# A change to a kernel

A Trainium2 kernel in Tile for eight cores. Each change is traced through the code before it is run; then its result is given, and at the end why.

## The inputs

From the reference program:

~~~python
kernel_name = 'mk_conv_seq_d2_conv_nchw512_f4ee38'
~~~

The reference program's inputs, by name, type and shape, before any split over the cores:

~~~text
x: bfloat16 [8, 512, 32, 32]
L0_conv_gn_weight: bfloat16 [512]
L0_conv_gn_bias: bfloat16 [512]
L0_conv_w_qkv: bfloat16 [1536, 512]
L0_conv_b_qkv: bfloat16 [1536]
L0_conv_w_proj: bfloat16 [512, 512]
L0_conv_b_proj: bfloat16 [512]
L1_conv_gamma: bfloat16 [512]
L1_conv_beta: bfloat16 [512]
L1_conv_q_w: bfloat16 [512, 512]
L1_conv_q_b: bfloat16 [512]
L1_conv_k_w: bfloat16 [512, 512]
L1_conv_k_b: bfloat16 [512]
L1_conv_v_w: bfloat16 [512, 512]
L1_conv_v_b: bfloat16 [512]
L1_conv_p_w: bfloat16 [512, 512]
L1_conv_p_b: bfloat16 [512]
~~~

## The kernel

This version passes the check below.

~~~python
from collections import deque
from contextlib import ExitStack
from concourse import bass, mybir
from concourse.libnrt import PhysicalAddress, logical_to_physical_core_id
from concourse.kernels.custom_comms.operand import get_peer_info
ET = mybir.EngineType
AF = mybir.ActivationFunctionType
OP = mybir.AluOpType
BF = mybir.dt.bfloat16
F32 = mybir.dt.float32
I32 = mybir.dt.int32
T = 1024
C = 512
LIM_LO = 2.0 ** -40
LIM_HI = 2.0 ** 40
def input_shard_spec():
    eight = ("core_a", "core_b", "hbm")
    return {"x": (eight, None, None, None), "L0_conv_w_proj": (eight, None), "L1_conv_k_w": (None, eight), "L1_conv_p_w": (eight, None)}
def make_identity(nc, t):
    nc.gpsimd.memset(t, 1.0)
    nc.gpsimd.affine_select(out=t, in_=t, pattern=[[-1, 128]], compare_op=OP.is_equal, fill=0.0, base=0, channel_multiplier=1)
def make_blocks(nc, t, size, value):
    n = 128 // size
    v = t.rearrange("p (g i) -> p g i", i=size)
    nc.gpsimd.memset(t, value)
    nc.gpsimd.affine_select(out=v, in_=v, pattern=[[-size, n], [0, size]], compare_op=OP.is_ge, fill=0.0, base=0, channel_multiplier=1)
    nc.gpsimd.affine_select(out=v, in_=v, pattern=[[size, n], [0, size]], compare_op=OP.is_ge, fill=0.0, base=size - 1, channel_multiplier=-1)
def kernel(tc, ins, outs):
    nc = tc.nc
    out = outs[0]
    ov = out.rearrange("b (ct p) h w -> p b ct (h w)", p=128)
    x_d = ins["x"].rearrange("b (ct p) h w -> p (b ct) (h w)", p=128)
    CH = 256
    NCH = T // CH
    with ExitStack() as es:
        const = es.enter_context(tc.tile_pool(name="const", bufs=1))
        work = es.enter_context(tc.tile_pool(name="work", bufs=1))
        pp = es.enter_context(tc.tile_pool(name="pp", bufs=4))
        pc = es.enter_context(tc.tile_pool(name="pc", bufs=2))
        small = es.enter_context(tc.tile_pool(name="small", bufs=4))
        psS = es.enter_context(tc.tile_pool(name="psS", bufs=3, space=bass.MemoryType.PSUM))
        psM = es.enter_context(tc.tile_pool(name="psM", bufs=2, space=bass.MemoryType.PSUM))
        es.enter_context(tc.manual_schedule(engines={ET.PE, ET.DVE, ET.Activation}))
        x = work.tile([128, 4, T], BF, name="x")
        for ct in range(4):
            (nc.sync if ct % 2 == 0 else nc.scalar).dma_start(out=x[:, ct], in_=x_d[:, ct])
        bq = ins["L0_conv_b_qkv"].rearrange("(hp h2 three j) -> three hp h2 j", h2=2, three=3, j=64)
        GW, GB, BQ, BP, GAM, BET, QB, VB2, PB, BV = range(10)
        names = {GW: "L0_conv_gn_weight", GB: "L0_conv_gn_bias", BP: "L0_conv_b_proj", GAM: "L1_conv_gamma", BET: "L1_conv_beta",
                 QB: "L1_conv_q_b", VB2: "L1_conv_v_b", PB: "L1_conv_p_b"}
        rows_a = const.tile([12, 128], BF, name="rows_a")
        rows_b = const.tile([28, 128], BF, name="rows_b")
        def load_vec(eng, i):
            dst = rows_a[4 * i:4 * i + 4, :] if i < 3 else rows_b[4 * i - 12:4 * i - 8, :]
            if i in names:
                eng.dma_start(out=dst, in_=ins[names[i]].rearrange("(a b) -> a b", b=128))
            else:
                eng.dma_start(out=dst.rearrange("a (h2 j) -> a h2 j", h2=2), in_=bq[0 if i == BQ else 2])
        load_vec(nc.sync, GW)
        load_vec(nc.sync, GB)
        load_vec(nc.sync, BQ)
        wr = work.tile([128, 4, C], BF, name="wr")
        nc.sync.dma_start(out=wr[:], in_=ins["L0_conv_w_qkv"].rearrange("(h x) c -> x h c", x=192)[0:128, 0:4])
        own = work.tile([128, C], BF, name="own")
        ownp = work.tile([64, C], BF, name="ownp")
        pid = nc.sync.partition_id()
        wown = ins["L0_conv_w_qkv"]
        nc.sync.dma_start(out=own[0:64], in_=wown[bass.ds(pid * 192 + 128, 64), :])
        nc.sync.dma_start(out=own[64:128], in_=wown[bass.ds((pid // 2) * 192 + (pid % 2) * 64 + 768, 64), :])
        nc.sync.dma_start(out=ownp[:], in_=ins["L0_conv_w_proj"][:, :])
        warm = const.tile([128, 512], BF, name="warm")
        nc.vector.memset(warm[:], 0.0)
        warmx = const.tile([128, 1], F32, name="warmx")
        nc.scalar.activation(warmx[:], warm[:, 0:1], AF.Exp)
        ident = const.tile([128, 128], BF, name="ident")
        make_identity(nc, ident[:])
        m16 = const.tile([128, 128], F32, name="m16")
        make_blocks(nc, m16[:], 16, 1.0 / 16)
        mhalf = const.tile([128, 4], F32, name="mhalf")
        nc.gpsimd.memset(mhalf[:], -0.5)
        m64 = const.tile([128, 128], F32, name="m64")
        make_blocks(nc, m64[:], 64, 1.0 / 64 / T)
        ones = const.tile([128, 128], BF, name="ones")
        nc.gpsimd.memset(ones[:], 1.0)
        mine = const.tile([128, 640], BF, name="mine")
        nc.gpsimd.memset(mine[:, 512:640], 0.0)
        vt = [work.tile([128, 8, 65], BF, name=f"vt{i}") for i in range(8)]
        for sb in range(8):
            nc.gpsimd.memset(vt[sb][:, :, 64:65], 1.0)
        def spin(n):
            ps = psS.tile([128, 512], F32, tag="S", name="spin")
            for i in range(n):
                nc.tensor.matmul(ps[:], lhsT=warm[:, 0:128], rhs=warm[:], start=True, stop=True)
        mine_a = work.tile([128, 4, 192], BF, name="mine_a", tag="r_L1_conv_q_w")
        every_a = work.tile([128, 8, 4 * 192], BF, name="every_a")
        ea = every_a[:].rearrange("p r (ct i) -> p r ct i", i=192)
        wT = [work.tile([128, 4, C], BF, name=f"wT{k}") for k in range(2)]
        wpT = work.tile([128, 4, C], BF, name="wpT")
        def flip_w(hp):
            ps = psS.tile([128, 2, 4, 128], BF, tag="S", name="tps")
            for e in range(2):
                for ct in range(4):
                    nc.tensor.transpose(ps[:, e, ct], wr[:, 2 * hp + e, ct * 128:(ct + 1) * 128], ident[:])
            def evac():
                for k in range(2):
                    nc.scalar.copy(wT[k][:, :, hp * 128:hp * 128 + 128].rearrange("p ct (e j) -> p e ct j", e=2), ps[:, :, :, 64 * k:64 * k + 64])
            return evac
        def flip_own():
            ps = psS.tile([128, 4, 192], BF, tag="S", name="ops")
            for ct in range(4):
                nc.tensor.transpose(ps[:, ct, 0:128], own[:, ct * 128:(ct + 1) * 128], ident[:])
                nc.tensor.transpose(ps[:, ct, 128:192], ownp[:, ct * 128:(ct + 1) * 128], ident[:64, :64])
            nc.scalar.copy(mine_a[:], ps[:])
        def gather_a():
            with tc.collective(replica_groups=[list(range(8))], shared_outs=[every_a[:]], sems=1) as cg:
                cg.remote_dma_broadcast_einops(every_a[:], mine_a[:].rearrange("p a b -> p (a b)"), remote_sem=cg.sems[0], repeat="R p f -> S p R f")
                cg.wait_inc(cg.sems[0], 16, acquire=[every_a[:]])
            for k in range(2):
                nc.gpsimd.tensor_copy(wT[k][:, :, 256:512].rearrange("p ct (h i) -> p ct h i", h=4),
                                      ea.rearrange("p (h k) ct i -> p k ct h i", k=2)[:, k, :, :, 64:128])
            nc.gpsimd.tensor_copy(wpT[:].rearrange("p ct (r i) -> p ct r i", r=8), ea[:, :, :, 128:192].rearrange("p r ct i -> p ct r i"))
        def affine(st, w, b):
            g = psM.tile([128, 4, 2], F32, tag="m", name="gps")
            gf = g[:].rearrange("p a b -> p (a b)")
            nc.tensor.matmul(gf, lhsT=m16[:], rhs=st[:].rearrange("p a b -> p (a b)"), start=True, stop=True)
            nc.tensor.transpose(vps[:], rows_a[:], ident[:12, :12])
            var = small.tile([128, 4], F32, name="var")
            gs = small.tile([128, 4, 2], F32, name="gs")
            nc.vector.tensor_copy(gs[:], g[:])
            nc.vector.tensor_tensor(var[:], gs[:, :, 0], gs[:, :, 0], OP.mult)
            nc.vector.tensor_tensor(var[:], gs[:, :, 1], var[:], OP.subtract)
            rs = small.tile([128, 4], F32, name="rs")
            nc.vector.tensor_scalar(var[:], in0=var[:], scalar1=0.0, scalar2=1e-5, op0=OP.max, op1=OP.add)
            nc.gpsimd.tensor_tensor(rs[:], var[:], mhalf[:, 0:4], OP.pow)
            late()
            flip_own()
            spin(4)
            nc.vector.tensor_copy(va[:].rearrange("p a b -> p (a b)"), vps[:])
            a = small.tile([128, 4], F32, name="a_g1")
            d = small.tile([128, 4], F32, name="d_g1")
            mw = small.tile([128, 4], F32, name="mw")
            nc.vector.tensor_tensor(mw[:], gs[:, :, 0], w, OP.mult)
            nc.vector.tensor_tensor(a[:], rs[:], w, OP.mult)
            nc.vector.tensor_tensor(d[:], rs[:], mw[:], OP.mult)
            nc.vector.tensor_tensor(d[:], b, d[:], OP.subtract)
            return a, d
        st1 = const.tile([128, 4, 2], F32, name="st1")
        junk = work.tile([128, T], BF, name="junk")
        va = const.tile([128, 3, 4], F32, name="va")
        vps = psM.tile([128, 12], BF, tag="m", name="vps")
        nc.scalar.activation(junk[:], x[:, 1], AF.Identity, scale=1.0 / T, accum_out=st1[:, 1, 0:1])
        nc.scalar.activation(junk[:], x[:, 1], AF.Square, scale=1.0 / 32, accum_out=st1[:, 1, 1:2])
        half3 = small.tile([128, 2], F32, name="half3")
        nc.scalar.activation(junk[:, 0:512], x[:, 3, 0:512], AF.Identity, scale=1.0 / T, accum_out=half3[:, 0:1])
        nc.scalar.activation(junk[:, 0:512], x[:, 3, 0:512], AF.Square, scale=1.0 / 32, accum_out=half3[:, 1:2])
        bs = {ct: small.tile([128, 2, 6], F32, name=f"bs{ct}") for ct in (0, 2, 3)}
        ag = {ct: small.tile([128, 2], F32, name=f"ag{ct}") for ct in (0, 2, 3)}
        m2 = small.tile([128, 1], F32, name="m2")
        def bn(ct, k):
            nc.vector.bn_stats(bs[ct][:, k], x[:, ct, k * 512:(k + 1) * 512])
        def agg(ct):
            nc.vector.bn_aggr(ag[ct][:], bs[ct][:].rearrange("p a b -> p (a b)"))
        def moments(ct):
            nc.vector.tensor_copy(st1[:, ct, 0:1], ag[ct][:, 0:1])
            nc.vector.scalar_tensor_tensor(st1[:, ct, 1:2], in0=ag[ct][:, 0:1], scalar=ag[ct][:, 0:1], in1=ag[ct][:, 1:2], op0=OP.mult, op1=OP.add)
        bn(0, 0)
        bn(0, 1)
        bn(2, 0)
        agg(0)
        bn(2, 1)
        moments(0)
        nc.vector.bn_stats(bs[3][:, 0], x[:, 3, 512:1024])
        agg(2)
        nc.vector.bn_aggr(ag[3][:], bs[3][:, 0])
        moments(2)
        nc.vector.scalar_tensor_tensor(m2[:], in0=ag[3][:, 0:1], scalar=ag[3][:, 0:1], in1=ag[3][:, 1:2], op0=OP.mult, op1=OP.add)
        nc.vector.scalar_tensor_tensor(st1[:, 3, 0:1], in0=ag[3][:, 0:1], scalar=0.5, in1=half3[:, 0:1], op0=OP.mult, op1=OP.add)
        nc.vector.scalar_tensor_tensor(st1[:, 3, 1:2], in0=m2[:], scalar=0.5, in1=half3[:, 1:2], op0=OP.mult, op1=OP.add)
        spin(12)
        flip_w(0)()
        late = flip_w(1)
        a1, d1 = affine(st1, va[:, GW], va[:, GB])
        gather_a()
        wks = work.tile([128, 4, 64], BF, name="wks")
        wps = work.tile([64, C], BF, name="wps")
        def load_w(name):
            t = work.tile([128, 4, C], BF, name="r_" + name)
            nc.sync.dma_start(out=t[:], in_=ins[name].rearrange("(ot p) c -> p ot c", p=128))
            return t
        for i in (BET, GAM, QB, VB2, BV, BP, PB):
            load_vec(nc.sync, i)
        w_qr = load_w("L1_conv_q_w")
        nc.sync.dma_start(out=wks[:], in_=ins["L1_conv_k_w"].rearrange("(ot p) c -> p ot c", p=128))
        nc.sync.dma_start(out=wps[:], in_=ins["L1_conv_p_w"][:, :])
        w_vr = load_w("L1_conv_v_w")
        h = work.tile([128, 4, T], BF, name="h")
        for th in range(2):
            cols = slice(th * 512, (th + 1) * 512)
            for ct in range(3):
                nc.vector.tensor_scalar(h[:, ct, cols], in0=x[:, ct, cols], scalar1=a1[:, ct:ct + 1], scalar2=d1[:, ct:ct + 1], op0=OP.mult, op1=OP.add)
            nc.scalar.activation(h[:, 3, cols], x[:, 3, cols], AF.Identity, scale=a1[:, 3:4], bias=d1[:, 3:4])
        q = [work.tile([128, T], BF, name=f"q{i}") for i in range(4)]
        k_ = [work.tile([128, T], BF, name=f"k{i}") for i in range(4)]
        aT = work.tile([128, 8, C], BF, name="aT")
        a_ = work.tile([128, 4, T], BF, name="a_")
        rall = const.tile([128, 72], F32, name="rall")
        rl0 = rall[:, 0:64].rearrange("p (a b) -> p a b", b=4)
        rl1 = rall[:, 64:72].rearrange("p (a b) -> p a b", b=2)
        rls = []
        def g_qk(hp, w, th):
            dst = (q if w == 0 else k_)[hp]
            ps = psM.tile([128, 512], F32, tag="m", name="qps")
            for ct in range(4):
                nc.tensor.matmul(ps[:], lhsT=wT[w][:, ct, hp * 128:(hp + 1) * 128], rhs=h[:, ct, th * 512:(th + 1) * 512], start=ct == 0, stop=ct == 3)
                if ct < 3:
                    yield
            if w == 1 and hp == 0:
                nc.scalar.copy(dst[:, th * 512:(th + 1) * 512], ps[:])
            elif w == 1:
                nc.vector.tensor_copy(dst[:, th * 512:(th + 1) * 512], ps[:])
            else:
                nc.vector.tensor_scalar(dst[:, th * 512:(th + 1) * 512], in0=ps[:], scalar1=va[:, BQ, hp:hp + 1], scalar2=None, op0=OP.add)
        def g_v(sb):
            ps = psM.tile([128, 512], F32, tag="m", name="vps2")
            for ct in range(4):
                nc.tensor.matmul(ps[:], lhsT=h[:, ct, sb * 128:(sb + 1) * 128], rhs=ea[:, :, ct, 0:64], start=ct == 0, stop=ct == 3)
                if ct < 3:
                    yield
            nc.vector.tensor_copy(vt[sb][:, :, 0:64], ps[:].rearrange("p (a b) -> p a b", b=64))
        def score(g):
            hp, th, sb = g // 16, g % 16 // 8, g % 8
            if g % 8 == 0:
                P[hp, th] = pp.tile([128, 2, 8, 512], BF, tag="P", name="P")
            S = psS.tile([128, 2, 512], F32, tag="S", name="S")
            for e in range(2):
                nc.tensor.matmul(S[:, e], lhsT=k_[hp][64 * e:64 * e + 64, sb * 128:(sb + 1) * 128],
                                 rhs=q[hp][64 * e:64 * e + 64, th * 512:(th + 1) * 512], start=True, stop=True)
            nc.scalar.activation(P[hp, th][:, :, sb], S[:], AF.Exp, scale=0.125)
        def g_av(hp, e, half):
            head = 2 * hp + e
            ps = psM.tile([128, 4, 65], F32, tag="m", name="avps")
            for i in range(4):
                for sb in range(8):
                    nc.tensor.matmul(ps[:, i], lhsT=P[hp, half][:, e, sb, i * 128:(i + 1) * 128], rhs=vt[sb][:, head], start=sb == 0, stop=sb == 7)
                if i < 3:
                    yield
            r = rl0[:, 2 * head + half]
            nc.vector.reciprocal(r, ps[:, :, 64])
            nc.vector.tensor_tensor(aT[:, half * 4:half * 4 + 4, head * 64:head * 64 + 64], ps[:, :, 0:64],
                                    r.unsqueeze(2).broadcast_to([128, 4, 64]), OP.mult)
        P = {}
        qk_half = lambda *a: list(g_qk(*a))
        v_proj = lambda *a: list(g_v(*a))
        attend = lambda *a: list(g_av(*a))
        def flip(hp, half, act=False):
            tp = psM.tile([128, 512], BF, tag="m", name="atp")
            for i in range(4):
                nc.tensor.transpose(tp[:, i * 128:(i + 1) * 128], aT[:, half * 4 + i, hp * 128:(hp + 1) * 128], ident[:])
            (nc.scalar.copy if act else nc.vector.tensor_copy)(a_[:, hp, half * 512:(half + 1) * 512], tp[:])
        every = work.tile([128, 8, 640], BF, name="every")
        M_t = work.tile([128, 4, C], BF, name="M", tag="wr")
        M = [M_t[:, 0:2], M_t[:, 2:4]]
        brow = const.tile([1, 2, C], BF, name="brow")
        vec = const.tile([128, 7, 4], F32, name="vec")
        vecb = const.tile([128, 7, 4], BF, name="vecb")
        raw = const.tile([128, 2, 4, 64], BF, name="raw")
        wpsT = const.tile([128, 4, 64], BF, name="wpsT")
        def vectors():
            ps = psM.tile([128, 28], BF, tag="m", name="vps2")
            nc.tensor.transpose(ps[:], rows_b[:], ident[:28, :28])
            nc.vector.tensor_copy(vec[:].rearrange("p a b -> p (a b)"), ps[:])
            nc.vector.tensor_copy(vecb[:].rearrange("p a b -> p (a b)"), ps[:])
        def col(i):
            return vec[:, i - 3]
        def colb(i, ct):
            return vecb[:, i - 3, ct:ct + 1]
        def flip_p():
            ps = psM.tile([128, 4, 64], BF, tag="m", name="pps")
            for mt in range(4):
                nc.tensor.transpose(ps[:, mt], wps[:, mt * 128:(mt + 1) * 128], ident[:64, :64])
            nc.vector.tensor_copy(wpsT[:], ps[:])
        def g_fold(i, l, r):
            ps = psM.tile([128, 4, 64], F32, tag="m", name="fps")
            for cb in range(4):
                for ot in range(4):
                    nc.tensor.matmul(ps[:, cb], lhsT=l[:, ot, cb * 128:(cb + 1) * 128], rhs=r[:, ot], start=ot == 0, stop=ot == 3)
                if cb % 2 == 0:
                    yield
            nc.vector.tensor_copy(raw[:, i], ps[:])
            nc.vector.tensor_tensor(mine[:, 256 * i:256 * i + 256].rearrange("p (a b) -> p a b", b=64), ps[:],
                                    col(GAM).unsqueeze(2).broadcast_to([128, 4, 64]), OP.mult)
        def fold_bias():
            ps = psM.tile([1, 2, 64], F32, tag="m", name="rps")
            for i, (b, w) in enumerate(((QB, wks), (VB2, wpsT))):
                for ct in range(4):
                    nc.tensor.matmul(ps[:, i], lhsT=colb(b, ct), rhs=w[:, ct], start=ct == 0, stop=False)
                for ct in range(4):
                    nc.tensor.matmul(ps[:, i], lhsT=colb(BET, ct), rhs=raw[:, i, ct], start=False, stop=ct == 3)
            nc.vector.tensor_copy(mine[0:1, 512:640], ps[:].rearrange("p a b -> p (a b)"))
        def gather():
            with tc.collective(replica_groups=[list(range(8))], shared_outs=[every[:]], sems=1) as cg:
                cg.remote_dma_broadcast_einops(every[:], mine[:], remote_sem=cg.sems[0], repeat="R p f -> S p R f")
                cg.wait_inc(cg.sems[0], 16, acquire=[every[:]])
        b0 = const.tile([128, 4], F32, name="b0")
        b1 = const.tile([128, 4], F32, name="b1")
        ub = const.tile([128, 4], F32, name="ub")
        def carried():
            ps = psM.tile([128, 4], F32, tag="m", name="bps")
            for ob in range(4):
                for ct in range(4):
                    nc.tensor.matmul(ps[:, ob:ob + 1], lhsT=wpT[:, ct, ob * 128:(ob + 1) * 128], rhs=colb(BV, ct), start=ct == 0, stop=ct == 3)
            nc.vector.tensor_tensor(b0[:], ps[:], col(BP), OP.add)
        def spread():
            for i in range(2):
                nc.gpsimd.tensor_copy(M[i][:].rearrange("p ct (r i) -> p r ct i", i=64), every[:, :, 128 * i:128 * i + 128].rearrange("p r (ct i) -> p r ct i", i=64))
            nc.gpsimd.tensor_copy(brow[:].rearrange("p b (r i) -> p r b i", i=64), every[0:1, :, 512:640].rearrange("p r (b i) -> p r b i", i=64))
        def gathered_bias():
            ps = psM.tile([128, 2, 4], F32, tag="m", name="gbps")
            for i in range(2):
                for cb in range(4):
                    nc.tensor.matmul(ps[:, i, cb:cb + 1], lhsT=brow[:, i, cb * 128:(cb + 1) * 128], rhs=ones[0:1, 0:1], start=True, stop=True)
            nc.vector.tensor_tensor(ub[:], ps[:, 0], col(GAM), OP.mult)
            nc.vector.tensor_tensor(b1[:], ps[:, 1], col(PB), OP.add)
        for w in range(2):
            qk_half(0, w, 0)
        qk_half(0, 1, 1)
        qk = lambda *a: ("b", lambda: g_qk(*a))
        vp = lambda sb: ("b", lambda: g_v(sb))
        av = lambda *a: ("b", lambda: g_av(*a))
        fd = lambda *a: ("b", lambda: g_fold(*a))
        fl = lambda hp, half: ("s", lambda: flip(hp, half))
        def publish():
            fold_bias()
            gather()
            spread()
        order = deque([
            qk(0, 0, 1), vp(0), vp(1), vp(2), vp(3), vp(4), qk(1, 0, 0), qk(1, 1, 0), vp(5), qk(1, 1, 1), vp(6), vp(7), qk(1, 0, 1),
            av(0, 0, 0), av(0, 1, 0), qk(2, 0, 0), qk(2, 1, 0), av(0, 0, 1), fl(0, 0), av(0, 1, 1), qk(2, 1, 1),
            av(1, 0, 0), fl(0, 1), qk(2, 0, 1), av(1, 1, 0), av(1, 0, 1), fl(1, 0), qk(3, 0, 0), qk(3, 1, 0), av(1, 1, 1), qk(3, 1, 1), ("s", vectors),
            av(2, 0, 0), fl(1, 1), qk(3, 0, 1), av(2, 1, 0), ("s", flip_p), av(2, 0, 1), fd(0, w_qr, wks), fl(2, 0), av(2, 1, 1), fd(1, w_vr, wpsT), fl(2, 1),
            av(3, 0, 0), ("s", publish), av(3, 1, 0), ("s", carried)])
        smalls, state = deque(), dict(now=None, done=0, fresh=True)
        def step():
            while state["now"] is None:
                if not order:
                    return False
                kind, f = order.popleft()
                if kind == "s":
                    smalls.append(f)
                else:
                    state.update(now=f(), done=0)
            if next(state["now"], 0) is None:
                state["done"] += 1
            else:
                state.update(now=None, fresh=False)
            return True
        quota, spent = 0.0, 0
        total = 4 * sum(kind == "b" for kind, _ in order)
        for g0 in range(0, 64, 3):
            for g in range(g0, min(g0 + 3, 64)):
                score(g)
                quota += 70 / 30 if g < 30 else (total - 70) / 34
            state["fresh"] = True
            while spent < quota and step():
                spent += 1
                if smalls and state["now"] is not None and (state["done"] == 3 or state["fresh"] and state["done"] <= 2):
                    smalls.popleft()()
        while step() or smalls:
            while smalls:
                smalls.popleft()()
        x1 = work.tile([128, 4, T], BF, name="x1")
        xb = work.tile([128, 4, T], BF, name="xb", tag="x")
        h2 = work.tile([128, 4, T], BF, name="h2", tag="h")
        u = work.tile([128, 4, T], BF, name="u", tag="aT")
        sAB = const.tile([128, 4, 2, 2], F32, name="sAB")
        pr = {}
        added = {(1, 1), (2, 1), (3, 1)}
        def proj(ob, th, cts, addx=False):
            if (ob, th) not in pr:
                if (ob, th) == (1, 1):
                    pr[ob, th] = psM.tile([128, 512], F32, tag="m", name="pps")[:]
                elif th:
                    pr[ob, th] = psS.tile([128, 512], F32, tag="S", name="pps")[:]
                else:
                    both = psS.tile([128, 2, 512], F32, tag="S", name="pps")
                    pr[ob, th], pr[ob + 1, th] = both[:, 0], both[:, 1]
            cols = slice(th * 512, (th + 1) * 512)
            if addx:
                nc.tensor.matmul(pr[ob, th], lhsT=ident[:], rhs=x[:, ob, cols], start=True, stop=False)
            for ct in cts:
                nc.tensor.matmul(pr[ob, th], lhsT=wpT[:, ct, ob * 128:(ob + 1) * 128], rhs=a_[:, ct, cols], start=ct == 0 and (ob, th) not in added, stop=ct == 3)
        def finish0(ob, th, mode=0):
            cols = slice(th * 512, (th + 1) * 512)
            sa, sb = sAB[:, ob, th, 0:1], sAB[:, ob, th, 1:2]
            if mode == 2:
                nc.scalar.activation(x1[:, ob, cols], pr[ob, th], AF.Identity, bias=b0[:, ob:ob + 1], accum_out=sa)
                nc.scalar.activation(junk[:, cols], pr[ob, th], AF.Square, bias=b0[:, ob:ob + 1], accum_out=sb)
                return
            nc.vector.scalar_tensor_tensor(x1[:, ob, cols], in0=pr[ob, th], scalar=b0[:, ob:ob + 1], in1=x[:, ob, cols], op0=OP.add, op1=OP.add, accum_out=sa)
            if mode == 1:
                nc.vector.scalar_tensor_tensor(junk[:, 0:512], in0=x1[:, ob, cols], scalar=1.0, in1=x1[:, ob, cols], op0=OP.mult, op1=OP.mult, accum_out=sb)
            else:
                nc.scalar.activation(junk[:, cols], x1[:, ob, cols], AF.Square, accum_out=sb)
        rs2 = {}
        def stats2(o):
            g = psM.tile([128, 2, 2], F32, tag="m", name="gps2")
            for th in range(2):
                nc.tensor.matmul(g[:], lhsT=m64[:], rhs=sAB[:, o:o + 2, th], start=th == 0, stop=th == 1)
            gs = small.tile([128, 2, 2], F32, name="gs2")
            nc.vector.tensor_copy(gs[:], g[:])
            var = small.tile([128, 2], F32, name="var2")
            nc.vector.tensor_tensor(var[:], gs[:, :, 0], gs[:, :, 0], OP.mult)
            nc.vector.tensor_tensor(var[:], gs[:, :, 1], var[:], OP.subtract)
            rs = small.tile([128, 2], F32, name="rs2")
            nc.vector.tensor_scalar(var[:], in0=var[:], scalar1=0.0, scalar2=1e-5, op0=OP.max, op1=OP.add)
            nc.gpsimd.tensor_tensor(rs[:], var[:], mhalf[:, 0:2], OP.pow)
            for i in range(2):
                rs2[o + i] = gs[:, i, 0:1], rs[:, i:i + 1]
        def apply2(ob):
            m, rs = rs2[ob]
            for th in range(2):
                cols = slice(th * 512, (th + 1) * 512)
                nc.vector.tensor_scalar(h2[:, ob, cols], in0=x1[:, ob, cols], scalar1=m, scalar2=rs, op0=OP.subtract, op1=OP.mult)
        for ob in range(2):
            proj(ob, 0, (0, 1, 2))
        flip(3, 0)
        attend(3, 0, 1)
        proj(0, 0, (3,))
        proj(1, 0, (3,))
        finish0(0, 0)
        finish0(1, 0)
        attend(3, 1, 1)
        proj(2, 0, (0, 1, 2, 3))
        proj(3, 0, (0, 1, 2, 3))
        flip(3, 1, act=True)
        finish0(2, 0)
        finish0(3, 0)
        proj(1, 1, (0, 1, 2), addx=True)
        proj(0, 1, (0, 1, 2))
        proj(1, 1, (3,))
        proj(0, 1, (3,))
        finish0(0, 1, 1)
        finish0(1, 1, 2)
        proj(2, 1, (0, 1, 2, 3), addx=True)
        stats2(0)
        finish0(2, 1, 2)
        proj(3, 1, (0, 1, 2, 3), addx=True)
        finish0(3, 1, 2)
        gathered_bias()
        spin(2)
        apply2(0)
        apply2(1)
        ut = {}
        def u_part(cb, th, cts):
            if (cb, th) not in ut:
                if cb < 3:
                    if (cb, 0) not in ut:
                        both = psS.tile([128, T], F32, tag="S", name="ups")
                        ut[cb, 0], ut[cb, 1] = both[:, 0:512], both[:, 512:1024]
                else:
                    ut[cb, th] = psM.tile([128, 512], F32, tag="m", name="ups2")[:]
            for ct in cts:
                nc.tensor.matmul(ut[cb, th], lhsT=M[ct // 2][:, ct % 2, cb * 128:(cb + 1) * 128], rhs=h2[:, ct, th * 512:(th + 1) * 512], start=ct == 0, stop=ct == 3)
        def u_all(cbs, cts):
            for cb in cbs:
                for th in range(2):
                    u_part(cb, th, cts)
        def u_out(cb, th, eng):
            cols = slice(th * 512, (th + 1) * 512)
            if eng == 0:
                nc.scalar.activation(u[:, cb, cols], ut[cb, th], AF.Identity, bias=ub[:, cb:cb + 1], scale=col(GAM)[:, cb:cb + 1])
            else:
                nc.vector.tensor_scalar(u[:, cb, cols], in0=ut[cb, th], scalar1=col(GAM)[:, cb:cb + 1], scalar2=ub[:, cb:cb + 1], op0=OP.mult, op1=OP.add)
        u_all((0, 1, 2), (0,))
        stats2(2)
        u_all((0, 1, 2), (1,))
        apply2(2)
        u_all((3,), (0, 1))
        apply2(3)
        u_all((0, 1, 2, 3), (2,))
        for cb in (3, 0, 1, 2):
            for th in range(2):
                u_part(cb, th, (3,))
            for th in range(2):
                u_out(cb, th, th)
        vn = [work.tile([128, C], BF, name=f"vn{i}", tag=f"vt{i}") for i in range(8)]
        def vn_proj(sb):
            ps = psM.tile([128, 512], F32, tag="m", name="nps")
            for ct in range(4):
                nc.tensor.matmul(ps[:], lhsT=h2[:, ct, sb * 128:(sb + 1) * 128], rhs=every[:, :, 256 + ct * 64:320 + ct * 64], start=ct == 0, stop=ct == 3)
            if sb % 2:
                nc.vector.tensor_copy(vn[sb][:], ps[:])
            else:
                nc.scalar.copy(vn[sb][:], ps[:])
        scale2 = float(C) ** -0.5
        grp = T // CH
        def scores1(ci, Pc, sg):
            S = psS.tile([128, grp, CH], F32, tag="S", name="S1")
            for i in range(grp):
                sb = sg * grp + i
                for ct in range(4):
                    nc.tensor.matmul(S[:, i], lhsT=h2[:, ct, sb * 128:(sb + 1) * 128], rhs=u[:, ct, ci * CH:(ci + 1) * CH], start=ct == 0, stop=ct == 3)
            nc.scalar.activation(Pc[:, sg * grp:(sg + 1) * grp], S[:], AF.Exp, scale=scale2)
        recv = [pp.tile([128, 8, 4, CH], BF, tag="P", name="recv") for _ in range(NCH)]
        flag = const.tile([1, 8], I32, name="flag")
        flags = const.tile([1, 8, 8], I32, name="flags")
        nc.gpsimd.memset(flag[:], 0)
        ccs = ExitStack()
        cc = ccs.enter_context(tc.collective(replica_groups=[list(range(8))], shared_outs=[r[:] for r in recv] + [flags[:]], sems=2 * NCH + 4))
        ys = [work.tile([128, 4, CH], BF, name=f"y{ci}", tag=f"q{ci}") for ci in range(NCH)]
        def send(ci):
            cols = slice(ci * CH, (ci + 1) * CH)
            rv = recv[ci]
            y = ys[ci]
            last = ci + 1 == NCH
            groups = [(ob, ob + 1) for ob in range(4)] if last else [(0, 2), (2, 3), (3, 4)] if ci + 2 == NCH else [(0, 2), (2, 4)]
            s0 = 2 * ci + last
            for arm in tc.SwitchCoreId([ET.Pool, ET.SP], n=128):
                rank = arm.logical % 8
                PA = lambda l: PhysicalAddress.from_phys(logical_to_physical_core_id(l, arm.node_id_4), node_id=arm.node_id_4)
                dst = PA(arm.logical - rank)
                if rank:
                    p = get_peer_info(arm.pa, dst)
                    for i, (o0, o1) in enumerate(groups):
                        cc.remote_dma(rv[:, rank, o0:o1], y[:, o0:o1], remote_sem=cc.sems[s0 + i], pid=p.peer_pid, routing_id=p.peer_routing_id, dma_engine_mask=p.peer_dma_mask)
                else:
                    if ci == 0:
                        cc.wait_entry_barrier(synchronizes=[])
                    tot = sum(get_peer_info(PA(arm.logical + j), dst).peer_dma_mask.bit_count() for j in range(1, 8))
                    for i, (o0, o1) in enumerate(groups):
                        if not last or i == 0:
                            for a, b in groups if last else [(o0, o1)]:
                                nc.sync.dma_start(out=ov[:, 0, a:b, cols], in_=y[:, a:b])
                        cc.wait_inc(cc.sems[s0 + i], tot, acquire=[rv[:, :, o0:o1]])
                        for ob in range(o0, o1):
                            nc.sync.dma_start(out=ov[:, 1:8, ob, cols], in_=rv[:, 1:8, ob])
        def rowsum1(Pc):
            lp = psS.tile([128, 2], F32, tag="S", name="lps")
            for i in range(2):
                for sb in range(8):
                    nc.tensor.matmul(lp[:, i:i + 1], lhsT=Pc[:, sb, i * 128:(i + 1) * 128], rhs=ones[:, 0:1], start=sb == 0, stop=sb == 7)
            r = rl1[:, len(rls)]
            rls.append(r)
            nc.vector.reciprocal(r, lp[:])
            dg = small.tile([128, 2, 128], BF, name="dg", bufs=2)
            for i in range(2):
                nc.vector.tensor_scalar(dg[:, i], in0=ident[:], scalar1=r[:, i:i + 1], scalar2=None, op0=OP.mult)
            return dg
        def spread1(dg):
            ps = psS.tile([128, CH], F32, tag="S", name="rbps")
            nc.tensor.matmul(ps[:], lhsT=ones[:], rhs=dg[:].rearrange("p a b -> p (a b)"), start=True, stop=True)
            rl = small.tile([128, CH], F32, name="rl", bufs=2)
            nc.scalar.copy(rl[:], ps[:])
            return rl
        def raise_flag():
            hi = small.tile([128, 1], F32, name="hi")
            nc.vector.tensor_reduce(hi[:], rall[:], axis=mybir.AxisListType.X, op=OP.max)
            lo = small.tile([128, 1], F32, name="lo")
            nc.vector.tensor_reduce(lo[:], rall[:], axis=mybir.AxisListType.X, op=OP.min)
            ok = small.tile([128, 1], F32, name="ok")
            nc.vector.tensor_scalar(ok[:], in0=lo[:], scalar1=LIM_LO, scalar2=None, op0=OP.is_ge)
            nc.vector.scalar_tensor_tensor(ok[:], in0=hi[:], scalar=LIM_HI, in1=ok[:], op0=OP.is_le, op1=OP.mult)
            bad = small.tile([128, 1], BF, name="bad")
            nc.vector.tensor_scalar(bad[:], in0=ok[:], scalar1=-1.0, scalar2=1.0, op0=OP.mult, op1=OP.add)
            return bad
        def send_flag(bad):
            ps = psS.tile([1, 1], F32, tag="S", name="badps")
            nc.tensor.matmul(ps[:], lhsT=bad[:], rhs=ones[:, 0:1], start=True, stop=True)
            nc.vector.tensor_copy(flag[:, 0:1], ps[:])
        def attend1(ci, Pc, rl, ob, mid=None):
            ps = psM.tile([128, CH], F32, tag="m", name="ops")
            for sb in range(8):
                nc.tensor.matmul(ps[:], lhsT=vn[sb][:, ob * 128:(ob + 1) * 128], rhs=Pc[:, sb], start=sb == 0, stop=sb == 7)
            if mid is not None:
                rl = spread1(mid)
            tmp = small.tile([128, CH], BF, name="tmp")
            nc.vector.tensor_tensor(tmp[:], ps[:], rl[:], OP.mult)
            nc.vector.tensor_tensor(ys[ci][:, ob], tmp[:], xb[:, ob, ci * CH:(ci + 1) * CH], OP.add)
            return rl
        Pc = [pc.tile([128, 8, CH], BF, tag="Pc", name="Pc")]
        for sb in range(4):
            vn_proj(sb)
        scores1(0, Pc[0], 0)
        scores1(0, Pc[0], 1)
        vn_proj(4)
        vn_proj(5)
        dg = rowsum1(Pc[0])
        vn_proj(6)
        vn_proj(7)
        rl = spread1(dg)
        for ob in range(4):
            nc.vector.tensor_scalar(xb[:, ob], in0=x1[:, ob], scalar1=b1[:, ob:ob + 1], scalar2=None, op0=OP.add)
        for ci in range(NCH):
            more = ci + 1 < NCH
            if more:
                Pc.append(pc.tile([128, 8, CH], BF, tag="Pc", name="Pc"))
                if ci + 2 < NCH:
                    scores1(ci + 1, Pc[ci + 1], 0)
            rl = attend1(ci, Pc[ci], rl, 0, None if more else dg)
            attend1(ci, Pc[ci], rl, 1)
            if ci + 2 == NCH:
                scores1(ci + 1, Pc[ci + 1], 0)
            if not more:
                send_flag(bad)
            if more and ci + 2 < NCH:
                scores1(ci + 1, Pc[ci + 1], 1)
            attend1(ci, Pc[ci], rl, 2)
            if ci + 2 == NCH:
                scores1(ci + 1, Pc[ci + 1], 1)
            elif more:
                dg = rowsum1(Pc[ci + 1])
            attend1(ci, Pc[ci], rl, 3)
            if ci + 2 == NCH:
                dg = rowsum1(Pc[ci + 1])
            elif more:
                rl = spread1(dg)
            if ci + 2 == NCH:
                bad = raise_flag()
            send(ci)
        cc.remote_dma_broadcast_einops(flags[:], flag[:], remote_sem=cc.sems[2 * NCH + 3], repeat="R p f -> S p R f")
        cc.wait_inc(cc.sems[2 * NCH + 3], 16, acquire=[flags[:]])
        ccs.close()
        anybad = const.tile([1, 1], I32, name="anybad")
        nc.vector.tensor_reduce(anybad[:], flags[:].rearrange("p a b -> p (a b)"), axis=mybir.AxisListType.X, op=OP.max)
        def softmax_rows(S, scale):
            Sf = S[:].rearrange("p a b -> p (a b)")
            nm = small.tile([128, 1], F32, name="nm")
            nc.vector.tensor_reduce(nm[:], Sf, axis=mybir.AxisListType.X, op=OP.max)
            nc.vector.tensor_scalar(nm[:], in0=nm[:], scalar1=-scale, scalar2=None, op0=OP.mult)
            Pn = pc.tile([128, 8, 128], BF, tag="Pc", name="Pn")
            l = small.tile([128, 1], F32, name="lrow")
            nc.scalar.activation(Pn[:].rearrange("p a b -> p (a b)"), Sf, AF.Exp, scale=scale, bias=nm[:], accum_out=l[:])
            nc.vector.reciprocal(l[:], l[:])
            nc.vector.tensor_scalar(Pn[:], in0=Pn[:], scalar1=l[:], scalar2=None, op0=OP.mult)
            tp = psM.tile([128, 8, 128], BF, tag="m", name="ptp")
            for sb in range(8):
                nc.tensor.transpose(tp[:, sb], Pn[:, sb], ident[:])
            PT = pc.tile([128, 8, 128], BF, tag="Pc", name="PT")
            nc.vector.tensor_copy(PT[:], tp[:])
            return PT
        v = nc.values_load(anybad[0:1, 0:1], min_val=0, max_val=128)
        with tc.If(v > 0):
            x = work.tile([128, 4, T], BF, name="x", tag="x")
            h = work.tile([128, 4, T], BF, name="h", tag="h")
            for ct in range(4):
                nc.sync.dma_start(out=x[:, ct], in_=x_d[:, ct])
                nc.vector.tensor_scalar(h[:, ct], in0=x[:, ct], scalar1=a1[:, ct:ct + 1], scalar2=d1[:, ct:ct + 1], op0=OP.mult, op1=OP.add)
            q = [work.tile([128, T], BF, name=f"q{i}", tag=f"q{i}") for i in range(4)]
            k_ = [work.tile([128, T], BF, name=f"k{i}", tag=f"k{i}") for i in range(4)]
            vt = [work.tile([128, 8, 65], BF, name=f"vt{i}", tag=f"vt{i}") for i in range(8)]
            aT = work.tile([128, 8, C], BF, name="aT", tag="aT")
            for hp in range(4):
                for w in range(2):
                    for th in range(2):
                        qk_half(hp, w, th)
            for sb in range(8):
                v_proj(sb)
            for hp in range(4):
                for tb in range(8):
                    for e in range(2):
                        S = psS.tile([128, 2, 512], F32, tag="S", name="Sf")
                        for th in range(2):
                            nc.tensor.matmul(S[:, th], lhsT=q[hp][64 * e:64 * e + 64, tb * 128:(tb + 1) * 128],
                                             rhs=k_[hp][64 * e:64 * e + 64, th * 512:(th + 1) * 512], start=True, stop=True)
                        PT = softmax_rows(S, 0.125)
                        ps = psM.tile([128, 64], F32, tag="m", name="afps")
                        head = 2 * hp + e
                        for sb in range(8):
                            nc.tensor.matmul(ps[:], lhsT=PT[:, sb], rhs=vt[sb][:, head, 0:64], start=sb == 0, stop=sb == 7)
                        nc.vector.tensor_copy(aT[:, tb, head * 64:head * 64 + 64], ps[:])
                for half in range(2):
                    flip(hp, half)
            pr.clear()
            added.clear()
            for th in range(2):
                for ob in range(4):
                    proj(ob, th, (0, 1, 2, 3))
                    finish0(ob, th)
            h2 = work.tile([128, 4, T], BF, name="h2", tag="h")
            u = work.tile([128, 4, T], BF, name="u", tag="aT")
            xb = work.tile([128, 4, T], BF, name="xb", tag="x")
            vn = [work.tile([128, C], BF, name=f"vn{i}", tag=f"vt{i}") for i in range(8)]
            for o in (0, 2):
                stats2(o)
                for ob in (o, o + 1):
                    apply2(ob)
                    nc.vector.tensor_scalar(xb[:, ob], in0=x1[:, ob], scalar1=b1[:, ob:ob + 1], scalar2=None, op0=OP.add)
            ut.clear()
            for cb in range(4):
                for th in range(2):
                    u_part(cb, th, (0, 1, 2, 3))
                for th in range(2):
                    u_out(cb, th, th)
            for sb in range(8):
                vn_proj(sb)
            yf = [work.tile([128, 2, 4, 256], BF, name=f"yf{half}", tag=("r_L1_conv_q_w", "r_L1_conv_v_w")[half]) for half in range(2)]
            for tb in range(8):
                S = psS.tile([128, 2, 512], F32, tag="S", name="Sf")
                for th in range(2):
                    for ct in range(4):
                        nc.tensor.matmul(S[:, th], lhsT=u[:, ct, tb * 128:(tb + 1) * 128], rhs=h2[:, ct, th * 512:(th + 1) * 512], start=ct == 0, stop=ct == 3)
                PT = softmax_rows(S, scale2)
                for ob in range(4):
                    ps = psM.tile([128, 128], F32, tag="m", name="ofps")
                    for sb in range(8):
                        nc.tensor.matmul(ps[:], lhsT=vn[sb][:, ob * 128:(ob + 1) * 128], rhs=PT[:, sb], start=sb == 0, stop=sb == 7)
                    nc.vector.tensor_tensor(yf[tb // 4][:, tb % 4 // 2, ob, tb % 2 * 128:tb % 2 * 128 + 128], ps[:], xb[:, ob, tb * 128:(tb + 1) * 128], OP.add)
            rf = [pp.tile([128, 8, 4, 256], BF, tag="P", name="rf") for _ in range(4)]
            with tc.collective(replica_groups=[list(range(8))], shared_outs=[r[:] for r in rf], sems=4) as cf:
                for i in range(4):
                    cf.remote_dma_broadcast_einops(rf[i][:].rearrange("p r a b -> p r (a b)"), yf[i // 2][:, i % 2].rearrange("p a b -> p (a b)"),
                                                   remote_sem=cf.sems[i], repeat="R p f -> S p R f")
                for i in range(4):
                    cf.wait_inc(cf.sems[i], 16, acquire=[rf[i][:]])
            for i in range(4):
                for ob in range(4):
                    nc.sync.dma_start(out=ov[:, :, ob, i * 256:(i + 1) * 256], in_=rf[i][:, :, ob])
~~~

## The check

Each version is built for the chip and then run in the instruction-level simulator with its race detector on. The run must end, and the outputs must be finite and agree with the reference within bounds. A version can fail by a data race, a semaphore race, a deadlock, NaN or inf, wrong values, a read of memory that it has not written, or a refusal by the build. The simulator fills memory that was never written with NaN and refuses most reads of bytes that still belong to an earlier tile. Tile gives a tile its slot at its first write; tiles of one tag take their slots in the order in which the code first writes them, while other ready work may be reordered; a deadlock over slots is found when the kernel is built. The race detector takes semaphore waits and drains, with what follows from them, as order. Queue order serves between TensorE's matmuls and transposes, except in the row-tile case below; on another engine it does not order a compute instruction's write after an earlier compute instruction's read, whatever the distance. It also counts as data races, when nothing orders them, two engines on one PSUM bank and 32-partition quadrant, reads included; two matmuls from different row tiles of one tiling mode into one bank and quadrant; and two Pool instructions in which different Q7 cores both read or both write the same 16 partitions, the cores being counted from each operand's start partition. A wait on an engine's compute instruction covers its earlier compute instructions. Most reads of SBUF or PSUM bytes last written under another tensor's name are refused, padding included.

## Change 1, to the kernel above

~~~diff
--- before.py
+++ after.py
@@ -363,8 +363,10 @@
             state["fresh"] = True
             while spent < quota and step():
                 spent += 1
-                if smalls and state["now"] is not None and (state["done"] == 3 or state["fresh"] and state["done"] <= 2):
+                if smalls and state["now"] is not None and state["fresh"] and state["done"] <= 1:
                     smalls.popleft()()
+            if smalls and (state["now"] is None or state["done"] == 3):
+                smalls.popleft()()
         while step() or smalls:
             while smalls:
                 smalls.popleft()()
@@ -528,9 +530,8 @@
                         cc.wait_entry_barrier(synchronizes=[])
                     tot = sum(get_peer_info(PA(arm.logical + j), dst).peer_dma_mask.bit_count() for j in range(1, 8))
                     for i, (o0, o1) in enumerate(groups):
-                        if not last or i == 0:
-                            for a, b in groups if last else [(o0, o1)]:
-                                nc.sync.dma_start(out=ov[:, 0, a:b, cols], in_=y[:, a:b])
+                        for a, b in ([[(0, 1), (1, 2), (2, 3)], [], [(3, 4)], []][i] if last else [(o0, o1)]):
+                            nc.sync.dma_start(out=ov[:, 0, a:b, cols], in_=y[:, a:b])
                         cc.wait_inc(cc.sems[s0 + i], tot, acquire=[rv[:, :, o0:o1]])
                         for ob in range(o0, o1):
                             nc.sync.dma_start(out=ov[:, 1:8, ob, cols], in_=rv[:, 1:8, ob])
~~~

### Trace

1. The diff, by hunk.
 - Hunk 1, first line: the pop inside `while spent < quota and step()` now needs `state["fresh"] and state["done"] <= 1`. The `done == 3` arm leaves the loop.
 - Hunk 1, added lines: after the loop, at most one small is popped per group of three scores, if `now is None` or `done == 3`. This moves `flip`, `flip_p` and `publish`, touching tag "m" of psM, `a_`, `wpsT` and `mine`.
 - Hunk 2: rank 0's own stores `ov[:, 0, a:b, cols]` for the last chunk are regrouped over i.

2. Which later bigs depend on a small? `g_fold` reads `col(GAM)`, written by `vectors`. `fd(1, w_vr, wpsT)` reads `wpsT`, written only by `flip_p` through `nc.vector.tensor_copy(wpsT[:], ps[:])`. Nothing in `step()` waits for pending smalls; it only appends them. So the positions must be counted.

3. Count of bigs in `order`: 13 in the first row, 7 in the second (20), 8 in the third (28), 7 in the fourth (35), 2 in the fifth (37). Thus total = 148. A qk, v or av yields three times and takes 4 steps. `g_fold` yields at cb 0 and 2 and takes 3 steps. Finishing a big sets `now=None, fresh=False`.

4. Quotas: 70 after ten groups, then 78/34 per score, 6.882 per group: 76.88, 83.76, 90.65, 97.53, 104.41, 111.29, 118.18, 125.06, 131.94, 138.82. `spent` ends at 77, 84, 91, 98, 105, 112, 119, 126, 132, 139. Float rounding near multiples of 7 ends with the tenth group and cannot shift these.

5. First trips. Bigs 1 to 18 have no small before them (steps 1 to 72). Step 73 pushes `fl(0,0)` with big 19, `fresh` already False from step 72. Group 11 ends at 77 with done = 1: no pop. Group 12: step 78 has done = 2, and step 84 ends big 21, so `now is None` and the new tail pops it. Its inputs, av(0,0,0) and av(0,1,0), are complete. Harmless delay.

6. Middle trips. Step 85 starts big 22, pushes `fl(0,1)`, fresh, done = 1: popped. Step 97 pushes `fl(1,0)`; it stays until 112, where big 28 ends, then pops. Step 113 pushes `vectors` with big 29, fresh, done = 1: popped at once, so `vec` exists before either fold. Step 117 pushes `fl(1,1)`; group 17 ends at 119 with done = 3: popped. So the question about `col(GAM)` is settled by step 113.

7. `flip_p`. Big 31 covers 121 to 124. Step 125 moves `flip_p` into `smalls` and starts big 32, done = 1, but `fresh` became False at step 120 (and again at 124). Step 126 gives done = 2, and group 18 ends: neither pop condition holds.

8. Group 19, steps 127 to 132. Step 127: done = 3, fresh True, but the new condition requires done at most 1. The removed arm would have popped here. Step 128 ends big 32, fresh False. Steps 129 to 131 run `fd(0, w_qr, wks)`, which does not use `wpsT`. Step 132 pushes `fl(2,0)` and starts av(2,1,1), done = 1. The tail test fails. `smalls` is [flip_p, fl(2,0)].

9. Group 20, steps 133 to 139. Step 133: done = 2. Step 134: done = 3. Step 135 ends big 34 and clears fresh. Step 136 starts big 35, `fd(1, w_vr, wpsT)`, whose first advance issues `rhs=r[:, ot]` for cb 0, with r = `wpsT`. No pop has occurred since step 119, and the tail pop is only reached after step 139.

10. Could another write fill `wpsT` earlier, or the scheduler move it? `wpsT` is a const tile whose only writer is inside `flip_p`. PE and DVE are under `manual_schedule`, and the read is written before the write, so no dependence of the read on that write exists. By step 138 the whole fold has consumed it; `flip_p` comes after the loop at 139 at the earliest.

11. Slots for psM: a small popped during a big uses one ring slot while the big holds the other; a tail pop at done = 3 does the same. Two slots serve that, with no third open accumulator.

12. Hunk 2: for the last chunk i = 0 stores (0,1), (1,2), (2,3); i = 2 stores (3,4); i = 1 and 3 store nothing. All four blocks go out once. For the other chunks the list is `[(o0, o1)]`, as formerly. Semaphore indices and `tot` waits are untouched, and `y` is read on rank 0 as before. This closes by coverage.

13. Weighing: the output regrouping is sound. The fold of the v and p weights reads `wpsT` before any instruction has written it, on a fixed traced order independent of timing. The forecast is a read of never-written memory, met before any NaN could reach an output.

Verdict before the run: it reads memory that it has not written, or goes out of bounds (chance of passing: 3 in 100).

### Result

The version read memory that it had not written, or went out of bounds.

~~~text
concourse.bass_interp.WorkerFailure: Worker process crashed during simulation: 1 (exit code 1), 2 (exit code 1), 3 (exit code 1), 4 (exit code 1), 5 (exit code 1), 6 (exit code 1), 7 (exit code 1), 8 (exit code 1)
Worker 1 raised RuntimeError: Attempt to read data for sbuf tensor wpsT_327 (id: 72) accessed memory that's uninitialized
(The other workers' errors are in this exception's `raised`, and on stderr.)
~~~

## Trying a fix

Trace steps 7 to 10 found this fault. The message's `wpsT_327` (id: 72) is the const tile `wpsT`, read by `fd(1, w_vr, wpsT)` from step 136 while `flip_p` was still in `smalls`. Queueing `flip_p` at step 89 lets the new tail pop run it at 91.

~~~diff
--- before.py
+++ after.py
@@ -337,6 +337,6 @@
             qk(0, 0, 1), vp(0), vp(1), vp(2), vp(3), vp(4), qk(1, 0, 0), qk(1, 1, 0), vp(5), qk(1, 1, 1), vp(6), vp(7), qk(1, 0, 1),
             av(0, 0, 0), av(0, 1, 0), qk(2, 0, 0), qk(2, 1, 0), av(0, 0, 1), fl(0, 0), av(0, 1, 1), qk(2, 1, 1),
-            av(1, 0, 0), fl(0, 1), qk(2, 0, 1), av(1, 1, 0), av(1, 0, 1), fl(1, 0), qk(3, 0, 0), qk(3, 1, 0), av(1, 1, 1), qk(3, 1, 1), ("s", vectors),
-            av(2, 0, 0), fl(1, 1), qk(3, 0, 1), av(2, 1, 0), ("s", flip_p), av(2, 0, 1), fd(0, w_qr, wks), fl(2, 0), av(2, 1, 1), fd(1, w_vr, wpsT), fl(2, 1),
+            av(1, 0, 0), fl(0, 1), qk(2, 0, 1), ("s", flip_p), av(1, 1, 0), av(1, 0, 1), fl(1, 0), qk(3, 0, 0), qk(3, 1, 0), av(1, 1, 1), qk(3, 1, 1), ("s", vectors),
+            av(2, 0, 0), fl(1, 1), qk(3, 0, 1), av(2, 1, 0), av(2, 0, 1), fd(0, w_qr, wks), fl(2, 0), av(2, 1, 1), fd(1, w_vr, wpsT), fl(2, 1),
             av(3, 0, 0), ("s", publish), av(3, 1, 0), ("s", carried)])
         smalls, state = deque(), dict(now=None, done=0, fresh=True)
~~~

At 91 big 23 has done = 3 and `smalls` holds only `flip_p`, so it pops 45 steps before the fold. The later pops stay put: `fl(1, 0)` at 112, `vectors` at 113, `fl(1, 1)` at 119. No big meets two pops, so two psM slots serve. `fl(2, 0)` pops at 146, and the rest drain before `proj`. The remaining risk is a second fault hidden by the first, in the late `publish` or the regrouped stores. Chance of passing: 92 in 100.

The patched version passed the check.

The run confirms that popping `flip_p` at 91, before the fold, removes the unwritten read; it was not run on a chip. The patch cures the fault by position, not by a gate: `vectors` at 113 still precedes the first fold at 129 only by count. What it gives up is the later place of `flip_p`, so PE now needs `wps` earlier. No run tested the regrouped stores alone.

## Why change 1 failed

The deciding rule is the code's order: `step()` only appends smalls and nothing makes a big wait for one, so a tile's producer must be popped before the big that reads it. Before the change the `done == 3` arm gave that protection, popping `flip_p` at 127.

By the code a chip would be harmed (not run): the fold would multiply leftover SBUF bytes into `mine`, which is broadcast to all cores.

The trace in hindsight. The forecast was right, by the right cause. Steps 7 to 9 decided it, and they hold. The recount gives the same 37 bigs and total 148, the same group ends from 77 to 139, pops after 84 and 112, at 85 and 113, and after 119. Step 10 put `flip_p` "after the loop at 139 at the earliest"; that bound holds, and by the count the actual pop comes after 146. The regrouped stores of step 12 remain in the patched version, whose pass shows no fault of theirs to the check. No step rested on left-out lines.

To carry over. When a change alters when queued helper work is popped, replay the queue with its real quotas and confirm that each helper writing a tile is popped before the first queued item that reads that tile.
